# A change to a kernel

A Trainium2 kernel in Tile for eight cores. Each change is traced through the code before it is run; then its result is given, and at the end why.

## The inputs

From the reference program:

~~~python
kernel_name = 'mk_perceiver_d1_seqx_r2_2c8477'
~~~

The reference program's inputs, by name, type and shape, before any split over the cores:

~~~text
x: bfloat16 [1, 512, 512]
ctx_1024: bfloat16 [1, 8192, 512]
L0_xattn_w_sim: bfloat16 [1536]
L0_xattn_b_sim: bfloat16 [1]
L0_xattn_W_qv: bfloat16 [2048, 512]
L0_xattn_b_qv: bfloat16 [512]
L0_attn_Wq: bfloat16 [512, 1024]
L0_attn_bq: bfloat16 [1024]
L0_attn_Wk: bfloat16 [512, 256]
L0_attn_bk: bfloat16 [256]
L0_attn_Wv: bfloat16 [512, 256]
L0_attn_bv: bfloat16 [256]
L0_attn_Wo: bfloat16 [1024, 512]
L0_attn_bo: bfloat16 [512]
L0_ffn_gate_w: bfloat16 [512, 8]
L0_ffn_sh_gate: bfloat16 [512, 1024]
L0_ffn_sh_up: bfloat16 [512, 1024]
L0_ffn_sh_down: bfloat16 [1024, 512]
L0_ffn_rt_gate: bfloat16 [8, 512, 1024]
L0_ffn_rt_up: bfloat16 [8, 512, 1024]
L0_ffn_rt_down: bfloat16 [8, 1024, 512]
~~~

## The kernel

This version passes the check below. Parts that the changes do not touch are left out, as marked.

~~~python
import numpy as np
import concourse.bass as bass
from concourse import mybir
from contextlib import ExitStack
AX = ("core_a", "core_b", "hbm")
GROUPS = [list(range(8))]
BF = mybir.dt.bfloat16
F32 = mybir.dt.float32
I32 = mybir.dt.int32
ACTF = mybir.ActivationFunctionType
ALU = mybir.AluOpType
AXX = mybir.AxisListType.X
CAP = 128
WARM0 = 8
def input_shard_spec():
    return {
        "ctx_1024": (None, AX, None),
        "L0_ffn_rt_gate": (AX, None, None),
        "L0_ffn_rt_up": (AX, None, None),
        "L0_ffn_rt_down": (AX, None, None),
    }
def _consts():
    p = np.arange(128)
    ident = np.eye(128, dtype=np.float32)
    e16 = (p[:, None] % 16 == np.arange(16)[None, :]).astype(np.float32)
    ustrict = (p[:, None] < p[None, :]).astype(np.float32)
    iota = np.broadcast_to(p[None, :].astype(np.float32), (128, 128)).copy()
# ... lines 28 to 52 left out
def kernel(tc, ins, outs):
# ... lines 54 to 67 left out
    mm = nc.tensor.matmul
    V, A, G = nc.vector, nc.scalar, nc.gpsimd
    st = ExitStack()
    ET = mybir.EngineType
    with st, tc.manual_schedule(engines={ET.PE, ET.Activation, ET.DVE, ET.SP}):
# ... lines 73 to 79 left out
        def S(name):
            return ps_s.tile([128, 512], F32, name=name, tag="s")
        def T(name, dt=BF):
            return ps_t.tile([128, 1024 if dt == BF else 512], dt, name=name, tag="t")
        def O(name):
            return ps_o.tile([128, 512], F32, name=name, tag="o")
        dma = nc.sync.dma_start
        xt = [p1.tile([128, 512], BF, name=f"xt{c}") for c in range(4)]
        ct = [p1.tile([128, 2, 512], BF, name=f"ct{j}") for j in range(4)]
        cv = ctx.rearrange("(p j) d -> p j d", j=8)
        identt = sb.tile([128, 128], BF, name="identt")
        w12 = sb.tile([12, 128], BF, name="w12")
        dma(out=xt[0][:], in_=x[0:128, :])
        dma(out=xt[1][:], in_=x[128:256, :])
        dma(out=identt[:], in_=c_id[:, :])
        dma(out=w12[:], in_=wsim.rearrange("(k p) -> k p", p=128))
# ... lines 96 to 100 left out
        xo = sb.tile([64, 512], BF, name="xo")
        for c in range(4):
            dma(out=xo[16 * c : 16 * c + 16, :], in_=x[bass.ds(pid * 16 + c * 128, 16), :])
        w1b = p1.tile([128, 512], BF, name="w1b")
        dma(out=w1b[:], in_=wsim[0:512].partition_broadcast(128))
        cf = sb.tile([128, 144], F32, name="cf")
        dma(out=cf[:], in_=c_f32[:, :])
        cbf = sb.tile([128, 528], BF, name="cbf")
        dma(out=cbf[:], in_=c_bf[:, :])
        wqv = p1.tile([128, 17, 512], BF, name="wqv")
# ... lines 111 to 114 left out
        dma(out=wqv[0:1, 16, :], in_=ins["L0_xattn_b_qv"][None, :])
        wkk = sb.tile([128, 5, 256], BF, name="wkk")
        wvv = sb.tile([128, 5, 256], BF, name="wvv")
        wq = sb.tile([128, 5, 1024], BF, name="wq")
        wkr = sb.tile([128, 5, 256], BF, name="wkr")
        wqp = sb.tile([128, 5, 1024], BF, name="wqp")
# ... lines 121 to 124 left out
        rope = sb.tile([128, 257], F32, name="rope")
        dma(out=rope[:], in_=c_rope[bass.ds(pid, 1), :, :].rearrange("a p f -> (a p) f"))
        ropv = rope[:, 0:256].rearrange("p (k s t) -> p k s t", k=2, s=2)
        eid = rope[:, 256:257]
        mrow = sb.tile([128, 128], BF, name="mrow")
        dma(out=mrow[:], in_=c_mask[bass.ds(pid, 1), :, :].rearrange("a p f -> (a p) f"))
        gwb = sb.tile([128, 4, 8], BF, name="gwb")
        dma(out=gwb[:], in_=ins["L0_ffn_gate_w"][:, :].rearrange("(c p) n -> p c n", p=128), allow_slow_non_contiguous=True)
        G.memset(wq[:, 4, :], 0.0)
        dma(out=wq[:, 0:4, :], in_=ins["L0_attn_Wq"][:, :].rearrange("(c p) n -> p c n", p=128))
        dma(out=wq[0:1, 4, :], in_=ins["L0_attn_bq"][None, :])
        wo = sb.tile([128, 9, 512], BF, name="wo")
        G.memset(wo[:, 8, :], 0.0)
        shg = sb.tile([128, 4, 1024], BF, name="shg")
        shu = sb.tile([128, 4, 1024], BF, name="shu")
        shd = sb.tile([128, 8, 512], BF, name="shd")
        rtg = sb.tile([128, 4, 1024], BF, name="rtg")
        rtu = sb.tile([128, 4, 1024], BF, name="rtu")
        rtd = sb.tile([128, 8, 512], BF, name="rtd")
        def load_o():
            wo_v = ins["L0_attn_Wo"][:, :].rearrange("(b h g d) n -> h d b g n", b=2, h=2, g=4)
            for hh in range(2):
                for b in range(2):
                    dma(out=wo[64 * hh : 64 * hh + 64, 4 * b : 4 * b + 4, :], in_=wo_v[hh, :, b])
            dma(out=wo[0:1, 8, :], in_=ins["L0_attn_bo"][None, :])
        def load_m(t_, src):
            dma(out=t_[:], in_=src.rearrange("(c p) n -> p c n", p=128))
        ident = identt[:]
        ustr = cbf[:, 0:128]
        iota = cbf[:, 128:256]
# ... lines 155 to 160 left out
        ones = sb.tile([128, 128], BF, name="ones")
        V.memset(ones[:], 1.0)
        wrm = sb.tile([128, 512], BF, name="wrm")
        V.memset(wrm[:], 0.0)
        def warm(n):
            w_ = S("warm")
            for _ in range(n):
                mm(w_[:, 0:512], lhsT=wrm[:, 0:128], rhs=wrm[:], start=True, stop=True)
        warm(WARM0)
        onesd = sb.tile([128, 128], BF, name="onesd")
        V.memset(onesd[:], 1.0 / 512.0)
        onesf = sb.tile([128, 128], F32, name="onesf")
        V.memset(onesf[:], 1.0)
        epst = sb.tile([128, 1], F32, name="epst")
        V.memset(epst[:], 1e-5)
        wf = sb.tile([128, 3, 4], F32, name="wf")
        w2f, w3f = wf[:, 1, :], wf[:, 2, :]
        gwf = sb.tile([128, 4, 8], F32, name="gwf")
        G.tensor_copy(gwf[:], gwb[:])
        e64 = sb.tile([128, 4, 64], BF, name="e64")
# ... lines 181 to 183 left out
        def rstd(out, var, P):
            A.activation(out, var, ACTF.Ln, bias=epst[0:P, :])
            A.activation(out, out, ACTF.Exp, scale=-0.5)
        def ln_stat(src, P, name):
            b6 = wk.tile([P, 6], F32, name=name + "_b6", tag="b6")
            mv = sb.tile([P, 2], F32, name=name + "_mv")
            rs = sb.tile([P, 1], F32, name=name + "_rs")
            V.bn_stats(b6[:], src)
            V.bn_aggr(mv[:], b6[:])
            return mv, rs
        def ln_rs(st_, P=128):
            rstd(st_[1][:], st_[0][:, 1:2], P)
        def ln_norm(dst, src, st_):
            V.tensor_scalar(dst, src, st_[0][:, 0:1], st_[1][:, 0:1], op0=ALU.subtract, op1=ALU.mult)
        hc = [p1.tile([128, 512], BF, name=f"hc{c}") for c in range(4)]
        gT = [p1.tile([128, 4, 256], BF, name=f"gT{h}") for h in range(2)]
        cT = [p1.tile([128, 4, 512], BF, name=f"cT{h}") for h in range(2)]
        def ctx_transpose(j2, pool, engs):
            dst = cT[j2 // 2][:, :, (j2 % 2) * 256 : (j2 % 2) * 256 + 256]
            for q_ in range(2):
                t = pool[0].tile([128, 1024], BF, name="ctp", tag=pool[1])
                for d_ in range(2):
                    for jj in range(2):
                        nc.tensor.transpose(t[:, (d_ * 2 + jj) * 128 : (d_ * 2 + jj + 1) * 128], ct[j2][:, jj, (2 * q_ + d_) * 128 : (2 * q_ + d_) * 128 + 128], ident)
                engs[q_](dst[:, 2 * q_ : 2 * q_ + 2], t[:, 0:512].rearrange("p (d k) -> p d k", d=2))
        def hc_transpose(h):
            for q_ in range(2):
                t = (ps_o if h else ps_s).tile([128, 1024], BF, name="htp", tag="o" if h else "s")
# ... lines 212 to 221 left out
        nmh = sb.tile([128, 4, 2], F32, name="nmh")
        negm = sb.tile([128, 4], F32, name="negm")
        lsum = sb.tile([128, 4], F32, name="lsum")
        lsh = sb.tile([128, 4, 2], F32, name="lsh")
        sts, pts, pTs = {}, {}, {}
        def smm(c, h):
            s = sts[c, h] = O("s") if c == 2 else S("s")
            for dc in range(4):
                mm(s[:], lhsT=gT[c // 2][:, dc, (c % 2) * 128 : (c % 2) * 128 + 128], rhs=cT[h][:, dc, :], start=(dc == 0), stop=(dc == 3))
            V.tensor_reduce(nmh[:, c, h : h + 1], s[:], axis=AXX, op=ALU.max, negate=True)
        def sexp(c):
            V.tensor_tensor(negm[:, c : c + 1], nmh[:, c, 0:1], nmh[:, c, 1:2], op=ALU.min)
            pts[c] = [wk.tile([128, 512], BF, name=f"pt{h}", tag=f"pt{h}") for h in range(2)]
            for h in range(2):
                A.activation(pts[c][h][:], sts[c, h][:], ACTF.Exp, bias=negm[:, c : c + 1], accum_out=lsh[:, c, h : h + 1])
        def ptrans(c):
            pTs[c] = []
            for h, eng in ((0, V.tensor_copy), (1, A.copy)):
                tp = T("ptp")
                for j in range(4):
                    nc.tensor.transpose(tp[:, j * 128 : j * 128 + 128], pts[c][h][:, j * 128 : j * 128 + 128], ident)
                pT = wk.tile([128, 4, 128], BF, name=f"pT{h}", tag=f"pT{h}", bufs=3)
                eng(pT[:].rearrange("p a b -> p (a b)"), tp[:, 0:512])
                pTs[c].append(pT)
        def pv(c, sl=slice(0, 512)):
            o = O("o")
            for j in range(8):
                mm(o[:, 0 : sl.stop - sl.start], lhsT=pTs[c][j // 4][:, j % 4, :], rhs=ct[j // 2][:, j % 2, sl], start=(j == 0), stop=(j == 7))
            return o
        a1 = sb.tile([128, 4], F32, name="a1")
        def a1_dot(c):
            junk = wk.tile([128, 512], BF, name="junk", tag="junk")
            V.scalar_tensor_tensor(junk[:], hc[c][:], 1.0, w1b[:], op0=ALU.mult, op1=ALU.mult, accum_out=a1[:, c : c + 1])
        wqb = sb.tile([128, 8], BF, name="wqb")
        wob = sb.tile([128, 9], BF, name="wob")
        wqs = sb.tile([128, 8], F32, name="wqs")
        wos = sb.tile([128, 9], F32, name="wos")
        def fold_rows(w, n, name):
            f = p1.tile([128, n, 128], F32, name=name)
            for j in range(0, n, 4):
                e = min(j + 4, n)
                G.tensor_tensor(f[:, j:e], w[:, j:e, 0:128], w[:, j:e, 128:256], op=ALU.add)
                for d in (256, 384):
                    G.tensor_tensor(f[:, j:e], f[:, j:e], w[:, j:e, d : d + 128], op=ALU.add)
            for d in (64, 32):
                G.tensor_tensor(f[:, :, 0:d], f[:, :, 0:d], f[:, :, d : 2 * d], op=ALU.add)
            return f
        def row_sum(k):
            junk = wk.tile([128, 512], BF, name="junka", tag="junka")
            A.activation(junk[:], wo[:, k, :], ACTF.Copy, accum_out=wos[:, k : k + 1])
        def reorder_q(b, h, eng):
            eng(
                wqp[:, :, b * 512 : b * 512 + 512].rearrange("p k (g h d) -> p k h g d", g=4, h=2)[:, :, h],
                wq[:, :, b * 512 + h * 256 : b * 512 + h * 256 + 256].rearrange("p k (g d) -> p k g d", g=4),
            )
        fq = fold_rows(wqv[:, 4:12, :], 8, "fq")
        pt_, po_, VC, AC = (ps_t, "t"), (ps_o, "o"), V.tensor_copy, A.copy
        s0 = ln_stat(xt[0][:], 128, "lx0")
        ln_rs(s0)
# ... lines 281 to 284 left out
        wt = T("wt")
        nc.tensor.transpose(wt[:, 0:12], w12[:], ident[0:12, 0:12])
        V.tensor_copy(wf[:].rearrange("p k c -> p (k c)"), wt[:, 0:12])
        ctx_transpose(0, po_, (AC, AC))
# ... lines 289 to 308 left out
        smm(2, 0)
        ptrans(0)
        smm(2, 1)
        sexp(2)
        a1_dot(1)
        smm(3, 0)
        ptrans(1)
        smm(3, 1)
        sexp(3)
        msend = sb.tile([128, 4], F32, name="msend")
        V.tensor_scalar_mul(msend[:], negm[:], -1.0)
        mall = sb.tile([128, 8, 4], F32, name="mall")
        with tc.collective(replica_groups=GROUPS, shared_outs=[mall[:]], sems=1) as cc:
            inc = cc.remote_dma_broadcast_einops(mall[:], msend[:], remote_sem=cc.sems[0], repeat="R p f -> S p R f")
            cc.wait_inc(cc.sems[0], inc, acquire=[mall[:]])
        ptrans(2)
        o0 = pv(0)
        mg = sb.tile([128, 4], F32, name="mg")
        V.tensor_reduce(mg[:], mall[:].rearrange("p r c -> p c r"), axis=AXX, op=ALU.max)
        wgt = sb.tile([128, 4], F32, name="wgt")
        V.tensor_tensor(wgt[:], msend[:], mg[:], op=ALU.subtract)
        V.tensor_copy(wo[0:1, 0, 0:1], mall[0:1, 0, 0:1])
        load_o()
        A.activation(wgt[:], wgt[:], ACTF.Exp)
        osA = p1.tile([128, 3, 516], BF, name="osA")
        osB = p1.tile([128, 1, 516], BF, name="osB")
        V.tensor_tensor(lsum[:], lsh[:, :, 0], lsh[:, :, 1], op=ALU.add)
        lw = sb.tile([128, 4], F32, name="lw")
        V.tensor_tensor(lw[:], lsum[:], wgt[:], op=ALU.mult)
        ptrans(3)
        V.tensor_scalar_mul(osA[:, 0, 0:512], o0[:], wgt[:, 0:1])
        for os_, sl in ((osA, slice(0, 3)), (osB, slice(3, 4))):
            G.memset(os_[:, :, 514:516], 0.0)
            G.tensor_copy(os_[:, :, 512], lw[:, sl])
            G.tensor_tensor(os_[:, :, 513], lw[:, sl], os_[:, :, 512], op=ALU.subtract)
        a1_dot(2)
        a1_dot(3)
        M = sb.tile([128, 4], F32, name="M")
        V.tensor_tensor(M[:], mg[:], a1[:], op=ALU.add)
        mx1 = sb.tile([128, 1], F32, name="mx1")
        V.tensor_reduce(mx1[:], M[:], axis=AXX, op=ALU.max)
        ln_rs(so, 64)
        V.tensor_reduce(wqs[:], fq[:, :, 0:32], axis=AXX, op=ALU.add)
        V.tensor_scalar_mul(wqb[:], wqs[:], 1.0 / 512.0)
        o1 = pv(1)
        A.activation(osA[:, 1, 0:512], o1[:], ACTF.Copy, scale=wgt[:, 1:2])
        o2 = pv(2)
        V.tensor_scalar_mul(osA[:, 2, 0:512], o2[:], wgt[:, 2:3])
        t = T("mxT", F32)
        nc.tensor.transpose(t[0:1, 0:128], mx1[:], identf)
        mxp = sb.tile([128, 1], F32, name="mxp")
        G.memset(mxp[:], 0.0)
        V.tensor_reduce(mxp[0:1, :], t[0:1, 0:128], axis=AXX, op=ALU.max)
        hco = sb.tile([64, 512], BF, name="hco")
        ln_norm(hco[:], xo[:], so)
        o3a = pv(3, slice(0, 256))
        fT = sb.tile([128, 17, 64], BF, name="fT")
        G.memset(fT[:, 16, :], 1.0)
        tT = T("hcoT")
        for dc in range(4):
            nc.tensor.transpose(tT[:, dc * 64 : dc * 64 + 64], hco[:, dc * 128 : dc * 128 + 128], ident[0:64, 0:64])
        V.tensor_copy(fT[:, 0:4, :].rearrange("p a b -> p (a b)"), tT[:, 0:256])
        t = T("mxB", F32)
        mm(t[:, 0:1], lhsT=onesf[:], rhs=mxp[:], start=True, stop=True)
        o3b = pv(3, slice(256, 512))
        nmx = sb.tile([128, 1], F32, name="nmx")
        V.tensor_scalar_mul(nmx[:], t[:, 0:1], -1.0)
        eb = sb.tile([128, 4], BF, name="eb")
        A.activation(eb[:], M[:], ACTF.Exp, bias=nmx[:, 0:1])
        A.activation(osB[:, 0, 0:256], o3a[:, 0:256], ACTF.Copy, scale=wgt[:, 3:4])
        V.tensor_scalar_mul(osB[:, 0, 256:512], o3b[:, 0:256], wgt[:, 3:4])
        t = T("hb", F32)
        for dc in range(4):
            for c in range(4):
                mm(t[:, dc : dc + 1], lhsT=hc[c][:, dc * 128 : dc * 128 + 128], rhs=eb[:, c : c + 1], start=(c == 0), stop=(c == 3))
        for c in range(4):
            mm(t[:, 4:5], lhsT=ones[:], rhs=eb[:, c : c + 1], start=(c == 0), stop=(c == 3))
        re = sb.tile([128, 1], F32, name="re")
        V.reciprocal(re[:], t[:, 4:5])
        hcbar = sb.tile([128, 4], F32, name="hcbar")
        V.tensor_scalar_mul(hcbar[:], t[:, 0:4], re[:, 0:1])
        V.tensor_tensor(fT[:, 12:16, :], fT[:, 0:4, :], hcbar[:].unsqueeze(2).to_broadcast([128, 4, 64]), op=ALU.mult)
        reorder_q(0, 0, A.copy)
        reorder_q(0, 1, A.copy)
        orA = p1.tile([128, 3, 516], BF, name="orA")
        orB = p1.tile([128, 1, 516], BF, name="orB")
        with tc.collective(replica_groups=GROUPS, shared_outs=[orA[:], orB[:]], sems=2) as cc:
            SZ = {"S": 8, "R": 8, "q": 16}
            incA = cc.remote_dma_broadcast_einops(orA[:], osA[:], remote_sem=cc.sems[0], rearrange="R (S q) c f -> S (R q) c f", sizes=SZ)
            incB = cc.remote_dma_broadcast_einops(orB[:], osB[:], remote_sem=cc.sems[1], rearrange="R (S q) c f -> S (R q) c f", sizes=SZ)
            cc.wait_inc(cc.sems[0], incA, acquire=[orA[:]])
            cc.wait_inc(cc.sems[1], incB, acquire=[orB[:]])
        fo = fold_rows(wo[:, 0:4, :], 4, "fo")
        mps = O("mps")
        x1ps = O("x1ps")
        def mean1(stop):
            for k in range(4, 12):
                mm(mps[:, 0:64], lhsT=wqb[:, k - 4 : k - 3].to_broadcast([128, 128]), rhs=fT[:, k, :], start=False, stop=(stop and k == 11), skip_group_check=True)
        first = True
        for n in range(4):
            mm(x1ps[:, n * 64 : n * 64 + 64], lhsT=xo[:, n * 128 : n * 128 + 128], rhs=ident[0:64, 0:64], start=first, stop=False, skip_group_check=True)
            first = False
        hq = T("hq", F32)
        rl = sb.tile([128, 64], F32, name="rl")
        hqv = hq[:, 0:256].rearrange("p (d t) -> p d t", d=4)
        def hq_all():
            for c in range(4):
                or_ = orB[:, 0] if c == 3 else orA[:, c]
                for u_ in range(2):
                    mm(hq[:, 256 + 16 * c : 272 + 16 * c], lhsT=or_[:, 512 + u_ : 513 + u_].to_broadcast([128, 128]), rhs=e16, start=(u_ == 0), stop=(u_ == 1))
                for dc in range(4):
                    mm(hq[:, dc * 64 + c * 16 : dc * 64 + c * 16 + 16], lhsT=or_[:, dc * 128 : dc * 128 + 128], rhs=e16, start=True, stop=True)
            V.reciprocal(rl[:], hq[:, 256:320])
            V.tensor_tensor(fT[:, 4:8, :], hqv, rl[:].unsqueeze(1).to_broadcast([128, 4, 64]), op=ALU.mult)
            V.tensor_tensor(fT[:, 8:12, :], fT[:, 4:8, :], fT[:, 0:4, :], op=ALU.mult)
        def x1_part(ks, last=False):
            for k in ks:
                for n in range(4):
                    mm(x1ps[:, n * 64 : n * 64 + 64], lhsT=wqv[:, k, n * 128 : n * 128 + 128], rhs=fT[:, k, :], start=False, stop=(last and k == 11), skip_group_check=True)
        x1_part([16, 0, 1, 2, 3, 12, 13])
        hq_all()
        x1_part([14, 15])
        x1b = sb.tile([128, 256], BF, name="x1b")
        A.copy(x1b[:], x1ps[:, 0:256])
        for dc in range(4):
            mm(mps[:, 0:64], lhsT=onesd[:], rhs=x1b[:, dc * 64 : dc * 64 + 64], start=(dc == 0), stop=False, skip_group_check=True)
        A.copy(shg[0:1, 0, 0:1], orB[0:1, 0, 0:1])
        load_m(shg, ins["L0_ffn_sh_gate"][:, :])
        load_m(shu, ins["L0_ffn_sh_up"][:, :])
        mean_s = sb.tile([128, 64], F32, name="mean_s")
        x1_part(range(4, 8))
        x1_part(range(8, 10))
        mean1(True)
        A.copy(mean_s[:], mps[:, 0:64])
        x1_part(range(10, 12), True)
        def rs_cols(d, name, nw):
            sq = sb.tile([128, 256], BF, name=name + "sq")
            A.activation(sq[:], d[:].rearrange("p c t -> p (c t)"), ACTF.Square)
            t = T(name + "st", F32)
            warm(2)
            for dc in range(4):
                mm(t[:, 0:64], lhsT=onesd[:], rhs=sq[:, dc * 64 : dc * 64 + 64], start=(dc == 0), stop=(dc == 3))
            warm(nw)
            rs = sb.tile([128, 64], F32, name=name + "rs")
            rstd(rs[:], t[:, 0:64], 128)
            return rs[:].unsqueeze(1).to_broadcast([128, 4, 64])
        d1 = sb.tile([128, 4, 64], F32, name="d1")
        V.tensor_tensor(d1[:], x1ps[:, 0:256].rearrange("p (c t) -> p c t", c=4), mean_s[:].unsqueeze(1).to_broadcast([128, 4, 64]), op=ALU.subtract)
        rs1 = rs_cols(d1, "l1", 3)
        x1s = sb.tile([128, 256], F32, name="x1s")
        A.copy(x1s[:], x1ps[:, 0:256])
        for k in range(4, 9):
            row_sum(k)
        reorder_q(1, 0, V.tensor_copy)
        reorder_q(1, 1, V.tensor_copy)
        x1T = sb.tile([128, 5, 64], BF, name="x1T")
        G.memset(x1T[:, 4, :], 1.0)
        V.tensor_tensor(x1T[:, 0:4, :], d1[:], rs1, op=ALU.mult)
        ks = wkk[:].rearrange("p k (h two r) -> p (k h) two r", two=2, r=32)
        kd = wkr[:].rearrange("p k (h two r) -> p (k h) two r", two=2, r=32)
        G.tensor_scalar_mul(kd[:, :, 0, :], ks[:, :, 1, :], -1.0)
        G.tensor_copy(kd[:, :, 1, :], ks[:, :, 0, :])
        KO = [4, 0, 1, 2, 3]
        kps = [O("kps"), T("kps1", F32)]
        for r, w_ in ((0, wkk), (1, wkr)):
            for b in range(2):
                for n_, kc in enumerate(KO):
                    mm(kps[r][:, b * 64 : b * 64 + 64], lhsT=w_[:, kc, b * 128 : b * 128 + 128], rhs=x1T[:, kc, :], start=(n_ == 0), stop=(n_ == 4))
        ksend = sb.tile([128, 2, 64], BF, name="ksend")
        vsend = sb.tile([64, 256], BF, name="vsend")
        k1_ = sb.tile([128, 2, 64], F32, name="k1_")
        k2_ = sb.tile([128, 2, 64], F32, name="k2_")
        kv_ = [kp[:, 0:128].rearrange("p (b t) -> p b t", b=2) for kp in kps]
        V.tensor_tensor(k1_[:], kv_[0], ropv[:, 0, 0, :].unsqueeze(1).to_broadcast([128, 2, 64]), op=ALU.mult)
        V.tensor_tensor(k2_[:], kv_[1], ropv[:, 0, 1, :].unsqueeze(1).to_broadcast([128, 2, 64]), op=ALU.mult)
        V.tensor_tensor(ksend[:], k1_[:], k2_[:], op=ALU.add)
        qb = sb.tile([128, 2, 4, 2, 4, 16], BF, name="qb")
        G.memset(qb[:], 0.0)
        qs = sb.tile([128, 2, 256], BF, name="qs")
        qc = sb.tile([128, 2, 256], BF, name="qc")
# ... lines 489 to 495 left out
        def v_mm(ns):
            for n_ in ns:
                mm(vps[0:64, 0:256], lhsT=x1T[:, KO[n_], :], rhs=wvv[:, KO[n_], :], start=(n_ == 0), stop=(n_ == 4))
# ... lines 499 to 508 left out
        kall = sb.tile([128, 8, 128], BF, name="kall")
        vall = sb.tile([128, 4, 256], BF, name="vall")
        with tc.collective(replica_groups=GROUPS, shared_outs=[kall[:], vall[:]], sems=2) as cc:
            inc = cc.remote_dma_broadcast_einops(kall[:], ksend[:].rearrange("p b t -> p (b t)"), remote_sem=cc.sems[0], repeat="R p f -> S p R f")
            inc2 = cc.remote_dma_broadcast_einops(vall[:], vsend[:], remote_sem=cc.sems[1], repeat="R (c q) f -> S (R q) c f", sizes={"R": 8, "q": 16, "c": 4})
            cc.wait_inc(cc.sems[0], inc, acquire=[kall[:]])
            cc.wait_inc(cc.sems[1], inc2, acquire=[vall[:]])
        G.tensor_copy(shd[0:1, 0, 0:1], vall[0:1, 0, 0:1])
        load_m(shd, ins["L0_ffn_sh_down"][:, :])
# ... lines 518 to 521 left out
        ot = sb.tile([128, 2, 4, 64], BF, name="ot")
# ... lines 523 to 527 left out
        def at_a(c):
            n = (c + 1) * 128
            for b in range(2):
                s = sat[c, b] = S("sa")
                mm(s[:, c * 128 : n], lhsT=expd, rhs=mrow[:], start=True, stop=False, skip_group_check=True)
                mm(s[:, 0:n], lhsT=qb[:, b, c].rearrange("p h g q -> p (h g q)"), rhs=kview[:, b, 0 : c + 1], start=False, stop=True, skip_group_check=True)
        def at_b(c):
            n = (c + 1) * 128
            pat[c] = [wk.tile([128, 512], BF, name=f"p_{b}", tag=f"p_{b}", bufs=3) for b in range(2)]
            las[c] = []
            nms = []
            for b in range(2):
                nm = wk.tile([128, 1], F32, name="nm", tag="nm", bufs=4)
                V.tensor_reduce(nm[:], sat[c, b][:, 0:n], axis=AXX, op=ALU.max, negate=True)
                nms.append(nm)
            for b in range(2):
                if c >= 2:
                    A.activation(pat[c][b][:, 0:n], sat[c, b][:, 0:n], ACTF.Exp, bias=nms[b][:])
                else:
                    la = wk.tile([128, 1], F32, name="la", tag="la", bufs=4)
                    A.activation(pat[c][b][:, 0:n], sat[c, b][:, 0:n], ACTF.Exp, bias=nms[b][:], accum_out=la[:])
                    las[c].append(la)
        def at_c(c):
# ... lines 551 to 556 left out
            for b in range(2):
                tp = T("ptt")
                PT = wk.tile([128, 4, 128], BF, name=f"PT{b}", tag=f"PT{b}", bufs=3)
# ... lines 560 to 567 left out
        def at_d(c, av, la, c0, w_):
            for b in range(2):
                for hh in range(2):
                    sl = slice(64 * hh, 64 * hh + 64)
                    for dst, is_l in ((av, False), (la, True)) if la is not None else ((av, False),):
                        dv = dst[sl, 0 : 8 * w_].rearrange("p (b g c q) -> p b c g q", b=2, g=4, q=16)[:, b, c - c0]
                        for k in range(c + 1):
                            rhs = PTt[c][b][:, k, hh * 64 : hh * 64 + 64].rearrange("p (g q) -> p g q", g=4)
                            lhsT = ones[:, 0:64] if is_l else vall[:, k, (2 * b + hh) * 64 : (2 * b + hh) * 64 + 64]
                            mm(dv, lhsT=lhsT, rhs=rhs, start=(k == 0), stop=(k == c), skip_group_check=True)
        rlas = {}
        def at_e_ln(la, c0, w_):
            rla = rlas[c0] = sb.tile([128, 8 * w_], F32, name=f"rla{c0}")
            A.activation(rla[:], la[:, 0 : 8 * w_], ACTF.Ln)
            A.activation(rla[:], rla[:], ACTF.Exp, scale=-1.0)
        def at_e_mul(av, c0, w_):
            V.tensor_tensor(ott[:, :, 16 * c0 : 16 * c0 + w_], av[:, 0 : 8 * w_].rearrange("p (bg t) -> p bg t", t=w_), rlas[c0][:].rearrange("p (bg t) -> p bg t", t=w_), op=ALU.mult)
# ... lines 585 to 605 left out
        x2ps = S("x2ps")
        mps2 = O("mps2")
        first = True
        for k in range(9):
            rhs = ot[:, (k - 1) // 4, (k - 1) % 4, :] if k else ones[:, 0:64]
            mm(mps2[:, 0:64], lhsT=wob[:, (k + 8) % 9 : (k + 8) % 9 + 1].to_broadcast([128, 128]), rhs=rhs, start=(k == 0), stop=(k == 8))
        g1 = sb.tile([128, 4, 64], F32, name="g1")
        V.tensor_tensor(g1[:], d1[:], mps2[:, 0:64].unsqueeze(1).to_broadcast([128, 4, 64]), op=ALU.subtract)
        for k in range(9):
            rhs = ot[:, (k - 1) // 4, (k - 1) % 4, :] if k else ones[:, 0:64]
            for n in range(4):
                mm(x2ps[:, n * 64 : n * 64 + 64], lhsT=wo[:, (k + 8) % 9, n * 128 : n * 128 + 128], rhs=rhs, start=first, stop=(k == 8), skip_group_check=True)
                first = False
        d2 = sb.tile([128, 4, 64], F32, name="d2")
        V.tensor_tensor(d2[:], x2ps[:, 0:256].rearrange("p (c t) -> p c t", c=4), g1[:], op=ALU.add)
        es1.close()
        p3 = st.enter_context(tc.sbuf_pool(name="p3", bufs=1, reuse_waits="tile"))
        rs2 = rs_cols(d2, "l2", 4)
        xnb = p3.tile([128, 4, 64], BF, name="xnb")
        for h_ in range(2):
            V.tensor_tensor(xnb[:, 2 * h_ : 2 * h_ + 2], d2[:, 2 * h_ : 2 * h_ + 2], rs2[:, 0:2], op=ALU.mult)
        xnf = p3.tile([128, 4, 64], F32, name="xnf")
        V.tensor_tensor(xnf[:], d2[:], rs2, op=ALU.mult)
        xrow = p3.tile([64, 512], BF, name="xrow")
        for h_, eng in ((0, A.copy), (1, V.tensor_copy)):
            t = T("xnr")
            for dc in range(2):
                nc.tensor.transpose(t[0:64, dc * 128 : dc * 128 + 128], xnb[:, 2 * h_ + dc, :], ident)
            eng(xrow[:, 256 * h_ : 256 * h_ + 256], t[0:64, 0:256])
        A.preload_act_table_set("silu_and_others")
        sg, su = O("sg"), O("su")
        def shared_in(ps_, w_, i0, i1):
            for i in range(i0, i1):
                for dc in range(4):
                    mm(ps_[:, i * 64 : i * 64 + 64], lhsT=w_[:, dc, i * 128 : i * 128 + 128], rhs=xnb[:, dc, :], start=(dc == 0), stop=(dc == 3))
        shared_in(sg, shg, 0, 3)
        lg = S("lg")
        for dc in range(4):
            mm(lg[0:64, 0:8], lhsT=xnf[:, dc, :], rhs=gwf[:, dc, :], start=(dc == 0), stop=(dc == 3))
        shared_in(sg, shg, 3, 8)
        shared_in(su, shu, 0, 8)
        lgs = p3.tile([64, 8], F32, name="lgs")
        V.tensor_copy(lgs[:], lg[0:64, 0:8])
        mx8 = p3.tile([64, 8], F32, name="mx8")
        V.max(mx8[:], lgs[:])
        ix8 = p3.tile([64, 8], mybir.dt.uint32, name="ix8")
        V.max_index(ix8[:], mx8[:], lgs[:])
        route = p3.tile([64, 4], BF, name="route")
        G.memset(route[:], 0.0)
        V.tensor_copy(route[:, 1:2], mx8[:, 0:1])
        V.tensor_copy(route[:, 0:1], ix8[:, 0:1])
        V.tensor_tensor(route[:, 2:3], mx8[:, 0:1], route[:, 1:2], op=ALU.subtract)
        xall = p3.tile([128, 4, 512], BF, name="xall")
        rall = p3.tile([128, 4, 4], BF, name="rall")
        with tc.collective(replica_groups=GROUPS, shared_outs=[xall[:], rall[:]], sems=2) as cc:
            i2 = cc.remote_dma_broadcast_einops(xall[:], xrow[:], remote_sem=cc.sems[0], repeat="R (c q) f -> S (R q) c f", sizes={"R": 8, "q": 16, "c": 4})
            i3 = cc.remote_dma_broadcast_einops(rall[:], route[:], remote_sem=cc.sems[1], repeat="R (c q) f -> S (R q) c f", sizes={"R": 8, "q": 16, "c": 4})
            cc.wait_inc(cc.sems[0], i2, acquire=[xall[:]])
            cc.wait_inc(cc.sems[1], i3, acquire=[rall[:]])
        fb = []
        def shared_down(i0, i1):
            for i in range(i0, i1):
                for h in range(2):
                    mm(fb[h][0:64, 0:256], lhsT=sact[:, i, :], rhs=shd[:, i, h * 256 : h * 256 + 256], start=(i == 0), stop=False, skip_group_check=True)
        sth = p3.tile([128, 512], F32, name="sth")
        A.activation(sth[:], sg[:], ACTF.Silu)
        x2b = p3.tile([128, 256], BF, name="x2b")
        x2s = p3.tile([128, 256], F32, name="x2s")
        x2lo = p3.tile([128, 256], BF, name="x2lo")
        x2row = p3.tile([64, 512], F32, name="x2row")
        V.tensor_tensor(x2s[:], x2ps[:, 0:256], x1s[:], op=ALU.add)
        G.tensor_copy(x2b[:], x2s[:])
        G.tensor_tensor(x2lo[:], x2s[:], x2b[:], op=ALU.subtract)
        msk = p3.tile([128, 4], BF, name="msk")
        V.tensor_scalar(msk[:], rall[:, :, 0], eid, None, op0=ALU.is_equal)
        scr = p3.tile([128, 4], F32, name="scr")
        V.tensor_tensor(scr[:], rall[:, :, 1], rall[:, :, 2], op=ALU.add)
        A.activation(scr[:], scr[:], ACTF.Tanh, scale=0.5)
        t = T("pos", F32)
        mm(t[:, 0:4], lhsT=ustr, rhs=msk[:], start=True, stop=False, skip_group_check=True)
        mm(t[:, 1:4], lhsT=ones[:], rhs=msk[:, 0:3], start=False, stop=False, skip_group_check=True)
        mm(t[:, 2:4], lhsT=ones[:], rhs=msk[:, 0:2], start=False, stop=False, skip_group_check=True)
        mm(t[:, 3:4], lhsT=ones[:], rhs=msk[:, 0:1], start=False, stop=True, skip_group_check=True)
        xr = S("xr")
        for dc in range(4):
            for x_ in (x2b, x2lo):
                mm(xr[0:64, dc * 128 : dc * 128 + 128], lhsT=x_[:, dc * 64 : dc * 64 + 64], rhs=ident, start=(x_ is x2b), stop=(x_ is x2lo))
        A.copy(x2row[:], xr[0:64, :])
        G.tensor_copy(rtd[0:1, 0, 0:1], rall[0:1, 0, 0:1])
        load_m(rtd, ins["L0_ffn_rt_down"][0])
        big = p3.tile([128, 4], F32, name="big")
        V.tensor_scalar(big[:], msk[:], -4096.0, 4096.0, op0=ALU.mult, op1=ALU.add)
        V.tensor_scalar(scr[:], scr[:], 0.5, 0.5, op0=ALU.mult, op1=ALU.add)
        cnti = p3.tile([1, 1], I32, name="cnti")
        pos = p3.tile([128, 4], F32, name="pos")
        V.tensor_tensor(pos[:], t[:, 0:4], big[:], op=ALU.add)
        oh8 = p3.tile([128, 4, 8], BF, name="oh8")
        V.tensor_tensor(oh8[:], iota[:, 0:8].unsqueeze(1).to_broadcast([128, 4, 8]), rall[:, :, 0:1].to_broadcast([128, 4, 8]), op=ALU.is_equal)
        def dispatch(k, pool, mid, after_xs):
            sel = pool.tile([128, 4, CAP], BF, name=f"sel{k}", tag=f"sel{min(k, 1)}")
            if k:
                pk = pool.tile([128, 4], F32, name=f"pk{k}", tag=f"pk{min(k, 1)}")
                V.tensor_scalar_add(pk[:], pos[:], -float(CAP) * k)
            else:
                pk = pos
            sels = pool.tile([128, 4, CAP], BF, name=f"sels{k}", tag=f"sels{min(k, 1)}")
            for c in range(4):
                V.tensor_scalar(sels[:, c, :], iota[:, 0:CAP], pk[:, c : c + 1], scr[:, c : c + 1], op0=ALU.is_equal, op1=ALU.mult)
            xs = [T("xs", F32), T("xs", F32)]
            for n_, c in enumerate((0, 1, 2, 3)):
                for dc in range(4):
                    mm(xs[dc // 2][:, (dc % 2) * CAP : (dc % 2) * CAP + CAP], lhsT=xall[:, c, dc * 128 : dc * 128 + 128], rhs=sels[:, c, :], start=(n_ == 0 and dc % 2 == 0), stop=(n_ == 3), skip_group_check=True)
            xsT = [pool.tile([128, 2, CAP], BF, name=f"xsT{k}_{h}", tag=f"xsT{min(k, 1)}_{h}") for h in range(2)]
            V.tensor_copy(xsT[0][:].rearrange("p a b -> p (a b)"), xs[0][:, 0 : 2 * CAP])
            A.copy(xsT[1][:].rearrange("p a b -> p (a b)"), xs[1][:, 0 : 2 * CAP])
            after_xs()
            actT = [pool.tile([128, 2, CAP], BF, name=f"actT{k}_{i}", tag=f"actT{min(k, 1)}_{i}") for i in range(4)]
            yp = [O("yp"), T("yp", F32)]
            def down(i2):
                for i in range(2):
                    I = i2 * 2 + i
                    for h in range(2):
                        mm(yp[h][0:CAP, 0:256], lhsT=actT[i2][:, i, :], rhs=rtd[:, I, h * 256 : h * 256 + 256], start=(I == 0), stop=(I == 7))
            for i2 in range(4):
                g, u = S("g"), S("u")
                for t_, w_ in ((g, rtg), (u, rtu)):
                    for i in range(2):
                        for dc in range(4):
                            I = i2 * 2 + i
                            mm(t_[:, i * CAP : i * CAP + CAP], lhsT=w_[:, dc, I * 128 : I * 128 + 128], rhs=xsT[dc // 2][:, dc % 2, :], start=(dc == 0), stop=(dc == 3))
                gv, uv = g[:, 0 : 2 * CAP], u[:, 0 : 2 * CAP]
                th = pool.tile([128, 2 * CAP], F32, name=f"th{k}_{i2}", tag=f"th{min(k, 1)}_{i2}")
                A.activation(th[:], gv, ACTF.Silu)
                V.tensor_tensor(actT[i2][:].rearrange("p a b -> p (a b)"), th[:], uv, op=ALU.mult)
                if i2 == 1:
                    for c in range(4):
                        V.tensor_scalar(sel[:, c, :], iota[:, 0:CAP], pk[:, c : c + 1], None, op0=ALU.is_equal)
                if i2:
                    down(i2 - 1)
                if i2 == 2:
                    stp = T("stp")
                    for c in range(4):
                        nc.tensor.transpose(stp[0:CAP, c * 128 : c * 128 + 128], sel[:, c, :], ident)
                    selT = pool.tile([128, 4, 128], BF, name=f"selT{k}", tag=f"selT{min(k, 1)}")
                    A.copy(selT[0:CAP].rearrange("p a b -> p (a b)"), stp[0:CAP, 0:512])
            mid()
            down(3)
            y = pool.tile([128, 512], BF, name=f"y{k}", tag=f"y{min(k, 1)}")
            V.tensor_copy(y[0:CAP, 0:256], yp[0][0:CAP, 0:256])
            A.copy(y[0:CAP, 256:512], yp[1][0:CAP, 0:256])
            return selT, y
        sact = p3.tile([128, 8, 64], BF, name="sact")
        def after_xs():
            V.tensor_tensor(sact[:].rearrange("p a b -> p (a b)"), sth[:], su[:], op=ALU.mult)
        def nop():
            pass
        def mid():
            fb.extend([O("fb0"), S("fb1")])
            shared_down(0, 1)
            t = S("cnt")
            for c in range(4):
                mm(t[0:1, 0:8], lhsT=ones[:, 0:1], rhs=oh8[:, c, :], start=(c == 0), stop=(c == 3))
            V.tensor_reduce(cnti[:], t[0:1, 0:8], axis=AXX, op=ALU.max)
        selT, y = dispatch(0, p3, mid, after_xs)
        shared_down(1, 2)
        psd = [p3.tile([128, 2, 512], BF, name=f"psd{h}") for h in range(2)]
        def unpermute(selT_, y_, add):
            for c in range(4):
                for h, eng in ((0, V.tensor_copy), (1, A.copy)):
                    sl = slice(256 * h, 256 * h + 256)
                    pp = T("pp", F32) if h else S("pp")
                    mm(pp[:, 0:256], lhsT=selT_[0:CAP, c, :], rhs=y_[0:CAP, sl], start=True, stop=True)
                    dst = psd[c // 2][:, c % 2, sl]
                    if add:
                        V.tensor_tensor(dst, dst, pp[:, 0:256], op=ALU.add)
                    else:
                        eng(dst, pp[:, 0:256])
        unpermute(selT, y, False)
        prv = [p3.tile([128, 2, 512], BF, name=f"prv{h}") for h in range(2)]
        def exchange_partials():
            with tc.collective(replica_groups=GROUPS, shared_outs=[prv[0][:], prv[1][:]], sems=2) as cc:
                SZ = {"S": 8, "R": 8, "q": 16}
                incs = [cc.remote_dma_broadcast_einops(prv[h][:], psd[h][:], remote_sem=cc.sems[h], rearrange="R (S q) c f -> S (R q) c f", sizes=SZ) for h in range(2)]
                for h in range(2):
                    cc.wait_inc(cc.sems[h], incs[h], acquire=[prv[h][:]])
        exchange_partials()
        shared_down(2, 8)
        fsend = [p3.tile([64, 256], BF, name=f"fsend{h}") for h in range(2)]
        fin = [p3.tile([128, 4, 256], BF, name=f"fin{h}") for h in range(2)]
        base = p3.tile([64, 2, 256], F32, name="base")
        def finish(again):
            if not again:
                for c, h in ((0, 0), (0, 1), (1, 0), (1, 1), (2, 0), (3, 0), (2, 1), (3, 1)):
                    mm(fb[h][0:64, 0:256], lhsT=e64[:, c, :], rhs=prv[c // 2][:, c % 2, h * 256 : h * 256 + 256], start=False, stop=(c == 3), skip_group_check=True)
                for dst in ((fsend[0][:], fsend[1][:]), (base[:, 0], base[:, 1])):
                    for h in range(2):
                        V.tensor_tensor(dst[h], fb[h][0:64, 0:256], x2row[:, h * 256 : h * 256 + 256], op=ALU.add)
            else:
                for h in range(2):
                    fp = O("fp")
                    for c in range(4):
                        mm(fp[0:64, 0:256], lhsT=e64[:, c, :], rhs=prv[c // 2][:, c % 2, h * 256 : h * 256 + 256], start=(c == 0), stop=(c == 3))
                    V.tensor_tensor(fsend[h][:], fp[0:64, 0:256], base[:, h, :], op=ALU.add)
            with tc.collective(replica_groups=GROUPS, shared_outs=[fin[0][:], fin[1][:]], sems=2) as cc:
                incs = [cc.remote_dma_broadcast_einops(fin[h][:], fsend[h][:], remote_sem=cc.sems[h], repeat="R (c q) f -> S (R q) c f", sizes={"R": 8, "q": 16, "c": 4}) for h in range(2)]
                for h in range(2):
                    cc.wait_inc(cc.sems[h], incs[h], acquire=[fin[h][:]])
            for h in range(2):
                dma(out=outs[0][0][:, 256 * h : 256 * h + 256].rearrange("(c p) d -> p c d", p=128), in_=fin[h][:])
        finish(False)
        peak = nc.values_load(cnti[0:1, 0:1], min_val=0, max_val=512)
        with tc.If(peak > CAP):
            unpermute(*dispatch(1, p3, nop, nop), False)
            with tc.If(peak > 2 * CAP):
                for k in range(2, (512 + CAP - 1) // CAP):
                    unpermute(*dispatch(k, p3, nop, nop), True)
            exchange_partials()
            finish(True)
~~~

## The check

Each version is built for the chip and then run in the instruction-level simulator with its race detector on. The run must end, and the outputs must be finite and agree with the reference within bounds. A version can fail by a data race, a semaphore race, a deadlock, NaN or inf, wrong values, a read of memory that it has not written, or a refusal by the build. The simulator fills memory that was never written with NaN and refuses most reads of bytes that still belong to an earlier tile. Tile gives a tile its slot at its first write; tiles of one tag take their slots in the order in which the code first writes them, while other ready work may be reordered; a deadlock over slots is found when the kernel is built.

## Change 1, to the kernel above

~~~diff
--- before.py
+++ after.py
@@ -256,8 +256,10 @@
         wob = sb.tile([128, 9], BF, name="wob")
         wqs = sb.tile([128, 8], F32, name="wqs")
         wos = sb.tile([128, 9], F32, name="wos")
-        def fold_rows(w, n, name):
+        def fold_rows(w, n, name, after=None):
             f = p1.tile([128, n, 128], F32, name=name)
+            if after is not None:
+                G.tensor_copy(f[:, 0, 0:1], after)
             for j in range(0, n, 4):
                 e = min(j + 4, n)
                 G.tensor_tensor(f[:, j:e], w[:, j:e, 0:128], w[:, j:e, 128:256], op=ALU.add)
@@ -321,26 +323,29 @@
         with tc.collective(replica_groups=GROUPS, shared_outs=[mall[:]], sems=1) as cc:
             inc = cc.remote_dma_broadcast_einops(mall[:], msend[:], remote_sem=cc.sems[0], repeat="R p f -> S p R f")
             cc.wait_inc(cc.sems[0], inc, acquire=[mall[:]])
+        o0 = pv(0)
         ptrans(2)
-        o0 = pv(0)
         mg = sb.tile([128, 4], F32, name="mg")
         V.tensor_reduce(mg[:], mall[:].rearrange("p r c -> p c r"), axis=AXX, op=ALU.max)
         wgt = sb.tile([128, 4], F32, name="wgt")
         V.tensor_tensor(wgt[:], msend[:], mg[:], op=ALU.subtract)
         V.tensor_copy(wo[0:1, 0, 0:1], mall[0:1, 0, 0:1])
         load_o()
+        shg_v = ins["L0_ffn_sh_gate"][:, :].rearrange("(c p) n -> p c n", p=128)
+        dma(out=shg[:, 0:2], in_=shg_v[:, 0:2])
         A.activation(wgt[:], wgt[:], ACTF.Exp)
         osA = p1.tile([128, 3, 516], BF, name="osA")
         osB = p1.tile([128, 1, 516], BF, name="osB")
         V.tensor_tensor(lsum[:], lsh[:, :, 0], lsh[:, :, 1], op=ALU.add)
         lw = sb.tile([128, 4], F32, name="lw")
         V.tensor_tensor(lw[:], lsum[:], wgt[:], op=ALU.mult)
-        ptrans(3)
         V.tensor_scalar_mul(osA[:, 0, 0:512], o0[:], wgt[:, 0:1])
         for os_, sl in ((osA, slice(0, 3)), (osB, slice(3, 4))):
             G.memset(os_[:, :, 514:516], 0.0)
             G.tensor_copy(os_[:, :, 512], lw[:, sl])
             G.tensor_tensor(os_[:, :, 513], lw[:, sl], os_[:, :, 512], op=ALU.subtract)
+        o1 = pv(1)
+        ptrans(3)
         a1_dot(2)
         a1_dot(3)
         M = sb.tile([128, 4], F32, name="M")
@@ -350,7 +355,6 @@
         ln_rs(so, 64)
         V.tensor_reduce(wqs[:], fq[:, :, 0:32], axis=AXX, op=ALU.add)
         V.tensor_scalar_mul(wqb[:], wqs[:], 1.0 / 512.0)
-        o1 = pv(1)
         A.activation(osA[:, 1, 0:512], o1[:], ACTF.Copy, scale=wgt[:, 1:2])
         o2 = pv(2)
         V.tensor_scalar_mul(osA[:, 2, 0:512], o2[:], wgt[:, 2:3])
@@ -398,7 +402,7 @@
             incB = cc.remote_dma_broadcast_einops(orB[:], osB[:], remote_sem=cc.sems[1], rearrange="R (S q) c f -> S (R q) c f", sizes=SZ)
             cc.wait_inc(cc.sems[0], incA, acquire=[orA[:]])
             cc.wait_inc(cc.sems[1], incB, acquire=[orB[:]])
-        fo = fold_rows(wo[:, 0:4, :], 4, "fo")
+        fo = fold_rows(wo[:, 0:4, :], 4, "fo", orB[:, 0, 0:1])
         mps = O("mps")
         x1ps = O("x1ps")
         def mean1(stop):
@@ -432,8 +436,8 @@
         A.copy(x1b[:], x1ps[:, 0:256])
         for dc in range(4):
             mm(mps[:, 0:64], lhsT=onesd[:], rhs=x1b[:, dc * 64 : dc * 64 + 64], start=(dc == 0), stop=False, skip_group_check=True)
-        A.copy(shg[0:1, 0, 0:1], orB[0:1, 0, 0:1])
-        load_m(shg, ins["L0_ffn_sh_gate"][:, :])
+        A.copy(shg[0:1, 2, 0:1], orB[0:1, 0, 0:1])
+        dma(out=shg[:, 2:4], in_=shg_v[:, 2:4])
         load_m(shu, ins["L0_ffn_sh_up"][:, :])
         mean_s = sb.tile([128, 64], F32, name="mean_s")
         x1_part(range(4, 8))
@@ -443,7 +447,7 @@
         x1_part(range(10, 12), True)
         def rs_cols(d, name, nw):
             sq = sb.tile([128, 256], BF, name=name + "sq")
-            A.activation(sq[:], d[:].rearrange("p c t -> p (c t)"), ACTF.Square)
+            V.tensor_tensor(sq[:], d[:].rearrange("p c t -> p (c t)"), d[:].rearrange("p c t -> p (c t)"), op=ALU.mult)
             t = T(name + "st", F32)
             warm(2)
             for dc in range(4):
@@ -459,8 +463,6 @@
         A.copy(x1s[:], x1ps[:, 0:256])
         for k in range(4, 9):
             row_sum(k)
-        reorder_q(1, 0, V.tensor_copy)
-        reorder_q(1, 1, V.tensor_copy)
         x1T = sb.tile([128, 5, 64], BF, name="x1T")
         G.memset(x1T[:, 4, :], 1.0)
         V.tensor_tensor(x1T[:, 0:4, :], d1[:], rs1, op=ALU.mult)
@@ -632,6 +634,13 @@
             for dc in range(2):
                 nc.tensor.transpose(t[0:64, dc * 128 : dc * 128 + 128], xnb[:, 2 * h_ + dc, :], ident)
             eng(xrow[:, 256 * h_ : 256 * h_ + 256], t[0:64, 0:256])
+        x2b = p3.tile([128, 256], BF, name="x2b")
+        x2s = p3.tile([128, 256], F32, name="x2s")
+        x2lo = p3.tile([128, 256], BF, name="x2lo")
+        x2row = p3.tile([64, 512], F32, name="x2row")
+        V.tensor_tensor(x2s[:], x2ps[:, 0:256], x1s[:], op=ALU.add)
+        G.tensor_copy(x2b[:], x2s[:])
+        G.tensor_tensor(x2lo[:], x2s[:], x2b[:], op=ALU.subtract)
         A.preload_act_table_set("silu_and_others")
         sg, su = O("sg"), O("su")
         def shared_in(ps_, w_, i0, i1):
@@ -669,13 +678,12 @@
                     mm(fb[h][0:64, 0:256], lhsT=sact[:, i, :], rhs=shd[:, i, h * 256 : h * 256 + 256], start=(i == 0), stop=False, skip_group_check=True)
         sth = p3.tile([128, 512], F32, name="sth")
         A.activation(sth[:], sg[:], ACTF.Silu)
-        x2b = p3.tile([128, 256], BF, name="x2b")
-        x2s = p3.tile([128, 256], F32, name="x2s")
-        x2lo = p3.tile([128, 256], BF, name="x2lo")
-        x2row = p3.tile([64, 512], F32, name="x2row")
-        V.tensor_tensor(x2s[:], x2ps[:, 0:256], x1s[:], op=ALU.add)
-        G.tensor_copy(x2b[:], x2s[:])
-        G.tensor_tensor(x2lo[:], x2s[:], x2b[:], op=ALU.subtract)
+        xr = S("xr")
+        for dc in range(4):
+            for x_ in (x2b, x2lo):
+                mm(xr[0:64, dc * 128 : dc * 128 + 128], lhsT=x_[:, dc * 64 : dc * 64 + 64], rhs=ident, start=(x_ is x2b), stop=(x_ is x2lo))
+        A.copy(rtd[0:1, 0, 0:1], rall[0:1, 0, 0:1])
+        load_m(rtd, ins["L0_ffn_rt_down"][0])
         msk = p3.tile([128, 4], BF, name="msk")
         V.tensor_scalar(msk[:], rall[:, :, 0], eid, None, op0=ALU.is_equal)
         scr = p3.tile([128, 4], F32, name="scr")
@@ -686,21 +694,13 @@
         mm(t[:, 1:4], lhsT=ones[:], rhs=msk[:, 0:3], start=False, stop=False, skip_group_check=True)
         mm(t[:, 2:4], lhsT=ones[:], rhs=msk[:, 0:2], start=False, stop=False, skip_group_check=True)
         mm(t[:, 3:4], lhsT=ones[:], rhs=msk[:, 0:1], start=False, stop=True, skip_group_check=True)
-        xr = S("xr")
-        for dc in range(4):
-            for x_ in (x2b, x2lo):
-                mm(xr[0:64, dc * 128 : dc * 128 + 128], lhsT=x_[:, dc * 64 : dc * 64 + 64], rhs=ident, start=(x_ is x2b), stop=(x_ is x2lo))
         A.copy(x2row[:], xr[0:64, :])
-        G.tensor_copy(rtd[0:1, 0, 0:1], rall[0:1, 0, 0:1])
-        load_m(rtd, ins["L0_ffn_rt_down"][0])
         big = p3.tile([128, 4], F32, name="big")
         V.tensor_scalar(big[:], msk[:], -4096.0, 4096.0, op0=ALU.mult, op1=ALU.add)
         V.tensor_scalar(scr[:], scr[:], 0.5, 0.5, op0=ALU.mult, op1=ALU.add)
         cnti = p3.tile([1, 1], I32, name="cnti")
         pos = p3.tile([128, 4], F32, name="pos")
         V.tensor_tensor(pos[:], t[:, 0:4], big[:], op=ALU.add)
-        oh8 = p3.tile([128, 4, 8], BF, name="oh8")
-        V.tensor_tensor(oh8[:], iota[:, 0:8].unsqueeze(1).to_broadcast([128, 4, 8]), rall[:, :, 0:1].to_broadcast([128, 4, 8]), op=ALU.is_equal)
         def dispatch(k, pool, mid, after_xs):
             sel = pool.tile([128, 4, CAP], BF, name=f"sel{k}", tag=f"sel{min(k, 1)}")
             if k:
@@ -755,7 +755,9 @@
             A.copy(y[0:CAP, 256:512], yp[1][0:CAP, 0:256])
             return selT, y
         sact = p3.tile([128, 8, 64], BF, name="sact")
+        oh8 = p3.tile([128, 4, 8], BF, name="oh8")
         def after_xs():
+            V.tensor_tensor(oh8[:], iota[:, 0:8].unsqueeze(1).to_broadcast([128, 4, 8]), rall[:, :, 0:1].to_broadcast([128, 4, 8]), op=ALU.is_equal)
             V.tensor_tensor(sact[:].rearrange("p a b -> p (a b)"), sth[:], su[:], op=ALU.mult)
         def nop():
             pass
@@ -791,7 +793,7 @@
         exchange_partials()
         shared_down(2, 8)
         fsend = [p3.tile([64, 256], BF, name=f"fsend{h}") for h in range(2)]
-        fin = [p3.tile([128, 4, 256], BF, name=f"fin{h}") for h in range(2)]
+        fin = [[p3.tile([128, 2, 256], BF, name=f"fin{h}_{g}") for g in range(2)] for h in range(2)]
         base = p3.tile([64, 2, 256], F32, name="base")
         def finish(again):
             if not again:
@@ -806,12 +808,13 @@
                     for c in range(4):
                         mm(fp[0:64, 0:256], lhsT=e64[:, c, :], rhs=prv[c // 2][:, c % 2, h * 256 : h * 256 + 256], start=(c == 0), stop=(c == 3))
                     V.tensor_tensor(fsend[h][:], fp[0:64, 0:256], base[:, h, :], op=ALU.add)
-            with tc.collective(replica_groups=GROUPS, shared_outs=[fin[0][:], fin[1][:]], sems=2) as cc:
-                incs = [cc.remote_dma_broadcast_einops(fin[h][:], fsend[h][:], remote_sem=cc.sems[h], repeat="R (c q) f -> S (R q) c f", sizes={"R": 8, "q": 16, "c": 4}) for h in range(2)]
-                for h in range(2):
-                    cc.wait_inc(cc.sems[h], incs[h], acquire=[fin[h][:]])
-            for h in range(2):
-                dma(out=outs[0][0][:, 256 * h : 256 * h + 256].rearrange("(c p) d -> p c d", p=128), in_=fin[h][:])
+            PC = [(h, g) for h in range(2) for g in range(2)]
+            with tc.collective(replica_groups=GROUPS, shared_outs=[fin[h][g][:] for h, g in PC], sems=4) as cc:
+                incs = [cc.remote_dma_broadcast_einops(fin[h][g][:], fsend[h][32 * g : 32 * g + 32, :], remote_sem=cc.sems[n], repeat="R (c q) f -> S (R q) c f", sizes={"R": 8, "q": 16, "c": 2}) for n, (h, g) in enumerate(PC)]
+                for n, (h, g) in enumerate(PC):
+                    cc.wait_inc(cc.sems[n], incs[n], acquire=[fin[h][g][:]])
+            for h, g in PC:
+                dma(out=outs[0][0][256 * g : 256 * g + 256, 256 * h : 256 * h + 256].rearrange("(c p) d -> p c d", p=128), in_=fin[h][g][:])
         finish(False)
         peak = nc.values_load(cnti[0:1, 0:1], min_val=0, max_val=512)
         with tc.If(peak > CAP):
~~~

### Trace

1. The hunks, in order.
- `fold_rows` gains `after`: a GpSimd copy into `f[:, 0, 0:1]`, p1 tile.
- `o0 = pv(0)` moves above `ptrans(2)`, and `o1 = pv(1)` above `ptrans(3)`: tags "o", "t", `pT0`, `pT1`. `shg[:, 0:2]` is loaded early on SP.
- `fo` gets `orB[:, 0, 0:1]` as `after`.
- The guard copy moves to `shg[0:1, 2, 0:1]`, and only `shg[:, 2:4]` is loaded there.
- `rs_cols` squares `d` on DVE instead of by ScalarE's `Square`.
- Both `reorder_q(1, ...)` calls are deleted: tile `wqp`.
- `x2b`, `x2s`, `x2lo` and their three operations move before `sg, su`.
- `xr` moves before `pos`, and the `rtd` guard goes from GpSimd to ScalarE.
- `oh8` moves into `after_xs`.
- `fin` becomes four [128, 2, 256] tiles; the final collective uses four semaphores and four output DMAs.

2. `G.tensor_copy(f[:, 0, 0:1], after)`: does the copied value survive? With n = 4, j = 0 gives e = 4, and the first `G.tensor_tensor(f[:, j:e], ...)` overwrites all 4 × 128 columns. `orB` is acquired by `cc.wait_inc(cc.sems[1], incB, acquire=[orB[:]])` before the call. Both operands are SBUF, legal for GpSimd. The `fq` call passes no `after`. The write-after-write is a tracked dependency on one tile.

3. Tag "o" now: can `pv(1)` wait for ever on a slot? First-write order is s(2,0), s(2,1), o0, o1, o2, o3a, o3b, the same as before. `sexp(2)` needs both of its s tiles, so at least two slots exist. It is written earlier and releases both; hence o0 and o1 can take slots without any later PE instruction. o2 needs o0 read by `V.tensor_scalar_mul(osA[:, 0, 0:512], ...)`, which stands ahead of it. No cycle.

4. Tags `pT0` and `pT1` have three slots. `ptrans(0)`, `ptrans(1)`, `ptrans(2)` fill them, and `ptrans(3)` takes the slot of c = 0, whose reader `pv(0)` is earlier on PE. The order of "t" tiles is unchanged. On DVE the osA multiply now precedes the copy of `ptrans(3)`; it waits for `A.activation(wgt[:], wgt[:], ACTF.Exp)`, which follows the copy of `ptrans(2)` on ScalarE and stands ahead of that of `ptrans(3)`. Every wait points backwards.

5. `shg`: are all four chunks written before `shared_in`? Chunks 0 and 1 come from `shg_v[:, 0:2]`, chunks 2 and 3 from `shg_v[:, 2:4]`, with the same `(c p) n -> p c n` mapping as `load_m`. The guard writes chunk 2, element 0, partition 0, then the second DMA overwrites it, ordered by the overlap. Nothing reads `shg` before either load. The name `shg_v` is defined before its second use. Complete coverage.

6. `sq`: `d` is an SBUF fp32 tile, read as both inputs from partition 0, with bf16 output. Two SBUF inputs in the same quadrant are the arrangement the Trainium skill's VectorE page recommends. Same values as `Square` up to rounding, for d1 and for d2.

7. The deletion: who writes `wqp[:, :, 512:1024]` now? The tile is `wqp = sb.tile([128, 5, 1024], BF, ...)`. The only printed writer is `reorder_q`, into `wqp[:, :, b * 512 : b * 512 + 512]` restricted to `[:, :, h]`. For b = 0 the two calls `reorder_q(0, 0, A.copy)` and `reorder_q(0, 1, A.copy)` fill columns 0 to 511 in each of 5 chunks. For b = 1 the two calls filled 512 to 1023, and both are removed. Could a plus line restore them? The hunk is -459,8 +463,6, two lines fewer; the preceding offset is +4, and the next hunk starts at 632 against 634, so nothing is inserted between. The hunks above and below contain no `reorder_q` and no write to `wqp`.

8. Is the second half read? The query projection lies in the left-out lines 489 to 495, or near them. What is printed bounds it: `qb` is [128, 2, 4, 2, 4, 16] with a b axis of 2, `qs` and `qc` are [128, 2, 256], and `at_a` runs `for b in range(2)` with `qb[:, b, c]`. Group 1 therefore needs queries. The permutation from (h g d) to (g h d) makes each 128-column block hold the h pair that partitions 0 to 127 of `qb` carry, so b = 1 needs its half as b = 0 does. A second writer in left-out lines would have made the deleted calls redundant; that remains the only printed-code escape. Otherwise PE reads 5 × 512 columns per partition that nothing has written: 5,120 bytes of NaN fill. No ordering is at issue, so this holds on every schedule.

9. `x2s` moved: `x2ps` is read there, after `d2`, before `lg` takes an "s" slot; `x1s` was written by `A.copy` long before. An earlier read of `x2ps` only frees its slot earlier. `x2b` and `x2lo` come from GpSimd on SBUF tiles, legal. `xr` starts and stops each pair inside its 128 columns and is read by `A.copy(x2row[:], xr[0:64, :])`.

10. The `rtd` guard: ScalarE reads `rall` after its acquire and writes one element; `load_m(rtd, ...)` follows and overwrites. `oh8` is first read in `mid`, which `dispatch` calls after `after_xs()`; later dispatches pass `nop`. Both close.

11. `fin`: for g = 1, `fsend[h][32:64, :]` is c = 2, q = 16, so 32 rows; the destination is (8 × 16) = 128 partitions, 2, 256. Old chunk c held row c·128 + p; g = 1 holds chunks 2 and 3, rows 256 to 511, and the DMA writes `outs[0][0][256:512, ...]`. Four semaphores pair by n with four waits. The map agrees.

12. Weighing: the moves of steps 2 to 6 and 9 to 11 close on their printed lines. The deletion in step 7 leaves half of `wqp` without a writer, and the b = 1 queries depend on it regardless of schedule. The forecast is a read of never-written memory at the query projection; NaN spreading into `qb` and the outputs would be the same fault reported later. The remaining doubt is the unseen projection lines.

Verdict before the run: it reads memory that it has not written, or goes out of bounds (chance of passing: 10 in 100).

### Result

The version read memory that it had not written, or went out of bounds.

~~~text
concourse.bass_interp.WorkerFailure: Worker process crashed during simulation: 1 (exit code 1), 2 (exit code 1), 3 (exit code 1), 4 (exit code 1), 5 (exit code 1), 6 (exit code 1), 7 (exit code 1), 8 (exit code 1)
Worker 1 raised RuntimeError: Attempt to read data for sbuf tensor wqp_158 (id: 25) accessed memory that's uninitialized
(The other workers' errors are in this exception's `raised`, and on stderr.)
~~~

## Trying a fix

Step 7 found it: the message's `wqp_158` is tile `wqp`, whose columns 512 to 1023 lost their writers with both `reorder_q(1, ...)` calls. All eight workers crashed; worker 1's error is printed. A repair must write that half before its reader; the old place supplies this.

~~~diff
--- before.py
+++ after.py
@@ -464,4 +464,6 @@
         for k in range(4, 9):
             row_sum(k)
+        reorder_q(1, 0, V.tensor_copy)
+        reorder_q(1, 1, V.tensor_copy)
         x1T = sb.tile([128, 5, 64], BF, name="x1T")
         G.memset(x1T[:, 4, :], 1.0)
~~~

The two calls fill columns 512 to 1023 of all five chunks from `wq`, before `x1T` is written and hence before any projection that uses it. They add no tile and no slot, and stand where the passing kernel had them. The remaining risk is a second fault that the crash hid, most likely around the four-semaphore final collective or the moved `xr`; both closed in the trace. Chance of passing: 90 in 100.

The patched version passed the check.

The run confirms that the two calls supply the missing half of `wqp` and that no further fault stopped the check; the patched version was not run on a chip. The patch cures the fault. It gives up the deletion of two VectorE copies between `row_sum` and `x1T`. They could also stand beside `reorder_q(0, 1, A.copy)`, which no run tested. The pass covers the change's other hunks together and proves none alone.

## Why change 1 failed

The deciding rule comes from the check: the simulator refuses most reads of memory that was never written, here the read of `wqp`. Before the change, the two calls with b = 1 protected the reader by filling their half of the tile.

The refusal shown is the simulator's. On a chip without such a check, whatever bytes lie there would serve as the group 1 query weights, and by the code's own data flow the result would be wrong; not run.

The trace in hindsight. The forecast before the first run was right. Step 7 decided it: it found `reorder_q` the only printed writer of `wqp` and the b = 1 half left without one. The 5,120 bytes of step 8 recount as 5 × 512 × 2.

Step 8 rested on left-out lines for the reader, as it said; the failing run shows that unwritten bytes of the tile are read, and the pass with the two calls back shows that they were what was missing. Step 3 inferred that at least two "o" slots exist, since the pool lines are left out.

No second fault showed. The patched version differs from the failing one only in the two calls, so the closures of steps 2 to 6 and 9 to 11 agree with its pass, in the simulator only.

To carry over. When a change deletes calls that fill part of a tile, list what the tile's remaining writers cover, by partition and column range, and compare it with what its readers index.
